# A change to a kernel

A Trainium2 kernel in raw Bass for eight cores. Each change is traced through the code before it is run; then its result is given, and at the end why.

## The inputs

From the reference program:

~~~python
kernel_name = 'mk_recurrent_d1_jaxref_r8_6a5a20'
~~~

The reference program's inputs, by name, type and shape, before any split over the cores:

~~~text
L0_attn_hidden_states: float32 [4, 1024, 256]
L0_attn_Wq: float32 [256, 2048]
L0_attn_bq: float32 [2048]
L0_attn_Wcmp: float32 [256, 1]
L0_attn_bcmp: float32 [1]
L0_attn_Wk: float32 [256, 128]
L0_attn_bk: float32 [128]
L0_attn_Wv: float32 [256, 128]
L0_attn_bv: float32 [128]
L0_attn_Wlk: float32 [256, 2048]
L0_attn_blk: float32 [2048]
L0_attn_Wlv: float32 [256, 2048]
L0_attn_blv: float32 [2048]
L0_attn_qn_w: float32 [128]
L0_attn_kn_w: float32 [128]
L0_attn_Wo: float32 [2048, 256]
L0_attn_bo: float32 [256]
L0_ffn_W1: float32 [1024, 256]
L0_ffn_W2: float32 [256, 1024]
L0_ffn_W3: float32 [1024, 256]
~~~

## The kernel

This version passes the check below. Parts that the changes do not touch are left out, as marked.

~~~python
from contextlib import ExitStack
import concourse.bass as bass
from concourse import mybir
F32, F16, BF16 = mybir.dt.float32, mybir.dt.float16, mybir.dt.bfloat16
ALU, ACT, AX = mybir.AluOpType, mybir.ActivationFunctionType, mybir.AxisListType
B, S, HID, NH, D, FF = 4, 1024, 256, 16, 128, 1024
CORES = 8
PARTS = CORES // B
P = 128
RATIO, TOPK = 4, 8
HALF = D // 4
ROT = 2 * HALF
KC = HID // P
NT = S // P
OWN = S // PARTS
QT = OWN // P
KVR = OWN + P
KT = KVR // P
KV0 = S - KVR
C = S // RATIO
# ... lines 21 to 23 left out
W = 512
TILES = NH * QT
HG = W // D
NG = NH // HG
QUADS = NG * QT
KEY, QRY = 0, 1
LAG_EXP, LAG_SEL, LAG_SCALE, LAG_TURN, LAG_PV = 1, 2, 3, 4, 5
# ... lines 31 to 36 left out
def layout(parts):
    at, out = 0, {}
    for name, width in parts:
        out[name] = (at, at + width)
        at += width
    return out, at
SM, SM_COLS = layout((("kw", D), ("qw", D), ("kws", ROT), ("qws", ROT), ("wcmp", HID), ("bcmp", 1), ("bk", D),
                      ("wkv", KC * 2 * D), ("bv", D), ("bo", HID), ("bvt", NH)))
CS, CS_COLS = layout((("ident", P), ("group", CT), ("had", P)))
BF, BF_COLS = layout((("ident", P), ("mask_l", 2 * 2 * P), ("mask_s", QT * C)))
ET = C // P
TAB_K, TAB_E, TAB_Q = 0, KT, KT + ET
TAB = KT + ET + QT
# ... lines 50 to 55 left out
        else:
            out += [(KEY, g, t + 1, QT * q - 4)]
        out += [(QRY, g, t, QT * q - 2)]
    return out
CHAIN = chain()
UNIT = {c[0:3]: n for n, c in enumerate(CHAIN)}
# ... lines 62 to 84 stand in the diff
    for m in jobs:
        jobs[m].sort(key=lambda j: (j[0] != TURN, j[0], j[1]))
# ... lines 87 to 92 stand in the diff
PLACE = {j: n for n, j in enumerate(ORDER)}
def units_at(task, m):
    return [n for n, c in enumerate(CHAIN) if c[3] - AHEAD[task] == m]
def program(nc, x, xown, wqkv, qkb, wo, w1t, w3t, w2t, small, consts, spread, tables, masks, out):
    ctx = ExitStack()
    with ctx:
# ... lines 99 to 102 left out
        def sem(name):
            return ctx.enter_context(nc.semaphore(name))
# ... lines 105 to 113 left out
        sml = sb("sml", [P, SM_COLS], F32)
# ... lines 115 to 119 left out
        ones_f = sb("ones_f", [P, P], F32)
# ... lines 121 to 126 left out
        bvh = sb("bvh", [P, NH], F32)
# ... lines 128 to 130 left out
        YB, SB, FB, RB = 3, 2, 4, 4
# ... lines 132 to 137 left out
        QB = 3
# ... lines 139 to 147 left out
        def scrap(name, rows=P):
            where, parts = (early_wof, early) if name in early else (early_w2f, also)
            return where[0:rows, parts[name][0]:parts[name][1]]
        xrow = scrap("x").rearrange("p (t h) -> p t h", t=NT)
        angles = scrap("tables").rearrange("p (t a d) -> p t a d", t=KT + ET, a=3)
        c_dot, c_lg = scrap("dot").rearrange("p (b h) -> p b h", b=2), scrap("lg")
# ... lines 154 to 173 left out
        f_a, f_g = (sml[:, SM["wkv"][0] + n * HID:SM["wkv"][0] + (n + 1) * HID] for n in range(2))
        def par(name, rows=slice(0, P)):
            a, b = SM[name]
            return sml[rows, a:b]
# ... lines 178 to 181 left out
        wkv = par("wkv").rearrange("p (k d) -> p k d", k=KC)
        def over_heads(row, n=HG):
            return row.rearrange("p (o d) -> p o d", o=1).broadcast_to([P, n, row.shape[1]])
        def per_head(col, n=HG, width=D):
            return col.rearrange("p (h o) -> p h o", o=1).broadcast_to([P, n, width])
        J = [bank("proj0"), bank("proj1"), bank("proj2")]
        SC = [bank("score0"), bank("score1")]
# ... lines 189 to 194 stand in the diff
        w_in = [sem("wq_in"), sem("wk_in"), sem("wv_in")]
        b_in = [sem("b_in0"), sem("b_in1")]
        w2_in, wo_in, xr_in, o_out = sem("w2_in"), sem("wo_in"), sem("xr_in"), sem("o_out")
        stage_in = [sem("stage_in%d" % i) for i in range(2)]
        set_done, tabk_ready, tabq_ready = sem("set_done"), sem("tabk_ready"), sem("tabq_ready")
        had_step, had_done = sem("had_step"), sem("had_done")
        stage_hi, stage_lo, bv_done = sem("stage_hi"), sem("stage_lo"), sem("bv_done")
        ln_stats, ln_aggr, ln_log, ln_rstd, xn_rows = (
            sem("ln_stats"), sem("ln_aggr"), sem("ln_log"), sem("ln_rstd"), sem("xn_rows"))
        xt_done, xth_done, xtl_done = sem("xt_done"), sem("xth_done"), sem("xtl_done")
        lg_done, lt_done, c_step, lw_sub, lw_exp, lw_done, wt_done, bd_done, ent_done, ent_copied = (
            sem("lg_done"), sem("lt_done"), sem("c_step"), sem("lw_sub"), sem("lw_exp"), sem("lw_done"),
            sem("wt_done"), sem("bd_done"), sem("ent_done"), sem("ent_copied"))
        ckv_done, ck_sq, ck_log, ck_rstd, ck_step, ck_turned, ckh_done, comp_done = (
            sem("ckv_done"), sem("ck_sq"), sem("ck_log"), sem("ck_rstd"), sem("ck_step"), sem("ck_turned"),
            sem("ckh_done"), sem("comp_done"))
        w_hi = [sem("wq_hi"), sem("wk_hi"), sem("wv_hi")]
        w_lo = [sem("wq_lo"), sem("wk_lo"), sem("wv_lo")]
        proj_done, biased, squared, summed = sem("proj_done"), sem("biased"), sem("squared"), sem("summed")
        fac_log, fac_done, q_negated = sem("fac_log"), sem("fac_done"), sem("q_negated")
        rot_parts, rotated, k_scaled = sem("rot_parts"), sem("rotated"), sem("k_scaled")
        hi_done, lo_done, v_done = sem("hi_done"), sem("lo_done"), sem("v_done")
        scores_done, scores_used, top8_done, locmax_done, max_done, exp_done = (
            sem("scores_done"), sem("scores_used"), sem("top8_done"), sem("locmax_done"), sem("max_done"),
            sem("exp_done"))
        sum_sel, den_done, sel_done, p_ready, turned, pt_ready, pv_done, ctx_done = (
            sem("sum_sel"), sem("den_done"), sem("sel_done"), sem("p_ready"), sem("turned"), sem("pt_ready"),
            sem("pv_done"), sem("ctx_done"))
        th_done, gate_done, hid_done = sem("th_done"), sem("gate_done"), sem("hid_done")
# ... lines 224 to 238 left out
        GROUPS = ((3, 4, 5, 6), (7,), (0, 1, 2))
# ... lines 240 to 248 left out
        CONTEXT_AFTER = {q * HG + HG - 1: q for q in range(QUADS)}
        paced = {nc.vector.engine: sem("dve_paced"), nc.gpsimd.engine: sem("pool_paced")}
# ... lines 251 to 254 left out
        def _(sp):
            def load_rows(n):
                a, b = ROWS[n]
                sp.dma_start(xrow[:, a:b, :],
                             x[a * P:b * P, :].rearrange("(t p) h -> p t h", p=P)).then_inc(x_in[n], 16)
            def load_weights(g, a):
                if g:
                    sp.wait_ge(w_lo[a], KC * g)
                sp.dma_start(wst[:, a, :, :].rearrange("p k d -> p (k d)"),
                             wqkv[g * P:g * P + P, a * KC * W:(a + 1) * KC * W]).then_inc(w_in[a], 16)
            def load_biases(g):
                if g >= 2:
                    sp.wait_ge(biased, UNIT[QRY, g - 2, QT - 1] + 1)
                sp.dma_start(qkb_in[:, g % 2, :, :].rearrange("p a d -> p (a d)"),
                             qkb[g * P:g * P + P, :]).then_inc(b_in[g % 2], 16)
# ... lines 270 to 288 stand in the diff
            load_weights(1, 0)
            sp.wait_ge(stage_lo, SCH)
            sp.dma_start(stg[0][:, :], w2t).then_inc(w2_in, 16)
            sp.wait_ge(ent_done, 2)
            sp.dma_start(wof[:, :, :].rearrange("p h d -> p (h d)"), wo).then_inc(wo_in, 16)
            load_weights(1, 2)
            for g in range(2, NG):
                load_biases(g)
                for a in (1, 0, 2):
                    load_weights(g, a)
            sp.wait_ge(had_step, 6)
            sp.dma_start(xio[:, :, :], xown.rearrange("(t p) h -> p t h", p=P)).then_inc(xr_in, 16)
            for t in range(QT):
                sp.wait_ge(tile_done, t + 1)
                sp.dma_start(out[t * P:t * P + P, :], xio[:, t, :]).then_inc(o_out, 16)
            sp.wait_ge(o_out, 16 * QT)
        @block.gpsimd
        def _(pool):
            def weights_low(g, a, k):
                pool.wait_ge(w_hi[a], g * KC + k + 1)
                pool.tensor_tensor(wcl[:, g % 2, a, k, :], wst[:, a, k, :], wch[:, g % 2, a, k, :],
                                   ALU.subtract).then_inc(w_lo[a], 1)
            def rotate(n):
                kind, _, j, _ = CHAIN[n]
                tab = (TAB_Q if kind == QRY else TAB_K) + j
                if n < len(UNIT):
                    pool.wait_ge(tabq_ready if kind == QRY else tabk_ready, 3)
                pool.wait_ge(biased, n + 1)
                if n >= RB:
                    pool.wait_ge(proj_done, PLACE[TURN, n - RB] + 1)
# ... lines 319 to 329 left out
            def k_scale(n):
                pool.wait_ge(fac_done, n + 1)
                pool.wait_ge(rotated, n + 1)
                to = rot[:, n % RB, :, :]
                pool.tensor_tensor(to, to, per_head(rk[:, n % FB, :]), ALU.mult).then_inc(k_scaled, 1)
            def scale(m):
# ... lines 336 to 354 left out
            def hadamard_stage(n, minus):
# ... lines 356 to 366 left out
                else:
                    pool.tensor_tensor(o[:, :, 0, :], a[:, :, 0, :], a[:, :, 1, :], ALU.add).then_inc(had_step, 1)
            def rope_tables(first, of, count, w, ws, done):
                at = slice(first, first + count)
                four = [P, count, 2, HALF]
                flat = "p t a d -> p t (a d)"
                def by_row(name):
                    return par(name)[:, 0:ROT].rearrange("p (o a d) -> p o a d", o=1, a=2).broadcast_to(four)
                cos = angles[:, of:of + count, 0:1, :].broadcast_to(four)
                pool.tensor_tensor(tabc[:, at, 0:ROT].rearrange("p t (a d) -> p t a d", a=2), cos, by_row(w),
                                   ALU.mult).then_inc(done, 1)
                pool.tensor_tensor(tabs[:, at, :].rearrange("p t (a d) -> p t a d", a=2), angles[:, of:of + count, 1:3, :],
                                   by_row(ws), ALU.mult).then_inc(done, 1)
            pool.memset(eps_c[:, 0:1], LN_EPS)
            pool.memset(eps_c[:, 1:2], RMS_EPS)
            pool.memset(eps_c[:, 2:3], RMS_EPS * D).then_inc(set_done, 1)
            pool.memset(ones_f[:, :], 1.0).then_inc(set_done, 1)
            pool.memset(prob[:, :, :], 0.0).then_inc(set_done, 1)
            for k in range(KC):
                weights_low(0, 1, k)
# ... lines 387 to 396 stand in the diff
                    if CHAIN[n][0] == KEY:
                        k_scale(n)
                for n in units_at("rotate", m):
# ... lines 400 to 406 stand in the diff
                if m in BUTTERFLY_STEPS:
                    hadamard_stage(*divmod(BUTTERFLY_STEPS.index(m), 2))
                if m in BASE_STEPS:
                    base(BASE_STEPS.index(m))
        @block.scalar
        def _(act):
            def weights_high(g, a, k):
                act.wait_ge(w_in[a], 16 * (g + 1))
                if g >= 2:
                    last = PLACE[VAL, (g - 1) * KT - 1] if a == 2 else PLACE[PROJ, UNIT[(QRY, KEY)[a], g - 2, (QT - 1, KT - 1)[a]]]
                    act.wait_ge(proj_done, last + 1)
                act.activation(wch[:, g % 2, a, k, :], wst[:, a, k, :], ACT.Copy).then_inc(w_hi[a], 1)
            def squares(n):
                act.wait_ge(biased, n + 1)
                if n >= SB:
                    act.wait_ge(summed, n - SB + 1)
                act.activation(sq[:, n % SB, :, :].rearrange("p h d -> p (h d)"),
                               y[:, n % YB, :, :].rearrange("p h d -> p (h d)"), ACT.Square).then_inc(squared, 1)
            def v_rows(n):
                act.wait_ge(proj_done, PLACE[VAL, n] + 1)
                g, j = divmod(n, KT)
                if g:
                    act.wait_ge(pv_done, keys_before(g, j))
                act.activation(vf[:, j, :, :].rearrange("p h d -> p (h d)"), bank_of(VAL, n)[:, :],
                               ACT.Copy).then_inc(v_done, 1)
            def factors(n):
                kind, g, t, _ = CHAIN[n]
                act.wait_ge(summed, n + 1)
                if kind == QRY:
                    at = (g * QT + t) % QB
                    first, to = nrq[:, at, :], rq[:, at, :]
                    act.activation(first, ss[:, n % FB, :], ACT.Ln, bias=eps_c[:, 2:3]).then_inc(fac_log, 1)
                else:
                    first = to = rk[:, n % FB, :]
                    act.activation(first, ss[:, n % FB, :], ACT.Ln, bias=eps_c[:, 1:2], scale=1.0 / D).then_inc(fac_log, 1)
                act.wait_ge(fac_log, n + 1)
                act.activation(to, first, EXP, scale=-0.5).then_inc(fac_done, 1)
            def q_negate(n):
                _, g, t, _ = CHAIN[n]
                at = (g * QT + t) % QB
                act.wait_ge(fac_done, n + 1)
                act.activation(nrq[:, at, :], rq[:, at, :], ACT.Copy, scale=-1.0).then_inc(q_negated, 1)
            def high(n):
                kind, g, j, _ = CHAIN[n]
                act.wait_ge(proj_done, PLACE[TURN, n] + 1)
                if kind == QRY:
                    q = g * QT + j
                    if q >= 2:
                        act.wait_ge(scores_done, (q - 1) * HG)
                    to = qh[:, q % 2, :, :]
                else:
                    if g:
                        act.wait_ge(scores_done, keys_before(g, j))
                    to = kh[:, :, j * P:j * P + P]
                act.activation(to, bank_of(TURN, n)[:, :].rearrange("p (h d) -> p h d", h=HG), ACT.Copy).then_inc(hi_done, 1)
            def exps(m):
# ... lines 463 to 465 left out
                act.activation(es[:, i, 0:ns], SC[i][:, 0:ns], EXP, bias=nm[:, i, 0:1],
                               scale=rq[:, q % QB, h:h + 1]).then_inc(scores_used, 1)
                act.activation(prob[:, h, C:W], sloc[:, i, :], EXP, bias=nm[:, i, 1:2],
                               scale=rq[:, q % QB, h:h + 1], accum_out=den[:, i, 1:2]).then_inc(exp_done, 1)
            def scale(m):
# ... lines 471 to 473 left out
                act.activation(prob[:, h, 0:ns], prob[:, h, 0:ns], ACT.Copy,
                               scale=rden[:, h, 0:1]).then_inc(psc_ready, 1)
# ... lines 476 to 516 left out
            def rows_high(n):
# ... lines 518 to 520 left out
                act.activation(xnh[:, k, cols], (SC, T)[g][k][:, 0:cols.stop - cols.start],
                               ACT.Copy).then_inc(xth_done, 1)
            def block_exp():
                act.wait_ge(lw_sub, 1)
                act.activation(c_lw[:, :, :], c_lw[:, :, :], EXP).then_inc(lw_exp, 1)
            def copy_entries():
                act.wait_ge(ent_done, 2)
                act.activation(c_ent[:, :, :].rearrange("p k c -> p (k c)"), T[1][:, :],
                               ACT.Copy).then_inc(ent_copied, 1)
            def compressed_squares():
                act.wait_ge(ck_step, 1)
                act.activation(scrap("sq"), scrap("y"), ACT.Square).then_inc(ck_sq, 1)
            def compressed_norms():
                act.wait_ge(ck_step, 3)
                act.activation(c_r[:, :], c_s[:, :], ACT.Ln, bias=eps_c[:, 1:2], scale=1.0 / D).then_inc(ck_log, 1)
                act.wait_ge(ck_log, 1)
                act.activation(c_r[:, :], c_r[:, :], EXP, scale=-0.5).then_inc(ck_rstd, 1)
            def compressed_high():
                act.wait_ge(ck_turned, 1)
                act.activation(ckh[:, :], T[0][:, 0:C], ACT.Copy).then_inc(ckh_done, 1)
            def plain_columns(first, count, w, done):
                act.activation(tabc[:, first:first + count, ROT:D], over_heads(par(w)[:, ROT:D], count),
                               ACT.Copy).then_inc(done, 1)
            act.wait_ge(set_done, 2)
            act.preload_act_table_set(LOG_EXP)
            norm_factors(0)
            for k in range(KC):
                weights_high(0, 1, k)
            rows_high(0)
# ... lines 550 to 575 stand in the diff
                        v_rows(n)
                    elif kind == TURN:
# ... lines 578 to 590 stand in the diff
                    if CHAIN[n][0] == QRY:
                        q_negate(n)
                if (n := PREP.get(m)) is not None:
                    staged_high(n)
                if 0 <= m - LAG_TURN < TILES:
                    turned_rows(m - LAG_TURN)
        @block.vector
        def _(dve):
            def add_bias(n):
                kind, g, j, _ = CHAIN[n]
                dve.wait_ge(b_in[g % 2], 16 * (g // 2 + 1))
                dve.wait_ge(proj_done, PLACE[PROJ, n] + 1)
                if n >= YB:
                    dve.wait_ge(squared, n - YB + 1)
                    dve.wait_ge(rotated, n - YB + 1)
                dve.tensor_tensor(y[:, n % YB, :, :].rearrange("p h d -> p (h d)"), bank_of(PROJ, n)[:, :],
                                  qkb_in[:, g % 2, int(kind == KEY), :], ALU.add).then_inc(biased, 1)
            def sum_squares(n):
                dve.wait_ge(squared, n + 1)
                dve.tensor_reduce(ss[:, n % FB, :], sq[:, n % SB, :, :], AX.X, ALU.add).then_inc(summed, 1)
            def low(n):
                kind, g, j, _ = CHAIN[n]
                dve.wait_ge(hi_done, n + 1)
                if kind == QRY:
                    q = g * QT + j
                    h, l = qh[:, q % 2, :, :], ql[:, q % 2, :, :]
                else:
                    h, l = kh[:, :, j * P:j * P + P], kl[:, :, j * P:j * P + P]
                dve.tensor_tensor(l, bank_of(TURN, n)[:, :].rearrange("p (h d) -> p h d", h=HG), h,
                                  ALU.subtract).then_inc(lo_done, 1)
# ... lines 621 to 645 left out
            def shift(m):
                (q, _, _, h), i = split_tile(m), m % 2
                dve.wait_ge(locmax_done, m + 1)
                dve.tensor_scalar(nm[:, i, :], st[:, i, 0:9:8], 0.1 * NEG, nrq[:, q % QB, h:h + 1], ALU.max,
                                  ALU.mult).then_inc(max_done, 1)
            def select(m):
# ... lines 652 to 654 left out
                dve.scalar_tensor_tensor(prob[:, h, 0:ns], marked[:, i, 0:ns], 0.5 * PICKED, es[:, i, 0:ns],
                                         ALU.is_ge, ALU.mult, accum_out=den[:, i, 0:1]).then_inc(sum_sel, 1)
            def guard(m):
                i = m % 2
                dve.wait_ge(sum_sel, m + 1)
                dve.tensor_scalar(den[:, i, :], den[:, i, :], DEN_MIN, 2.0, ALU.max, ALU.mult).then_inc(den_done, 1)
            def factors(m):
                dve.wait_ge(den_done, m + 1)
                dve.reciprocal(rden[:, m % HG, :], den[:, m % 2, :]).then_inc(sel_done, 1)
            def row_statistics(n):
                dve.wait_ge(x_in[n], 16)
                for t in GROUPS[n]:
                    dve.bn_stats(lns[:, t, :], xrow[:, t, :]).then_inc(ln_stats, 1)
                dve.wait_ge(ln_stats, sum(len(g) for g in GROUPS[:n + 1]))
                by_itself(dve)
                for t in GROUPS[n]:
                    dve.bn_aggr(lnm[:, t, :], lns[:, t, :]).then_inc(ln_aggr, 1)
            def normalise_rows(n):
                dve.wait_ge(ln_rstd, n + 1)
                for t in GROUPS[n]:
                    dve.tensor_scalar(xrow[:, t, :], xrow[:, t, :], lnm[:, t, 0:1], lnr[:, t:t + 1], ALU.subtract,
                                      ALU.mult).then_inc(xn_rows, 1)
            def rows_low(n):
                g, k = divmod(n, KC)
                dve.wait_ge(xth_done, n + 1)
# ... lines 680 to 692 stand in the diff
                return v.rearrange("c (o t) -> c o t", o=1).broadcast_to([CT, RATIO, NT])
            def logits_less_maxima():
                dve.wait_ge(lt_done, 1)
                dve.tensor_scalar(c_lw[:, :, :].rearrange("c r t -> c (r t)"), X[0:CT, LG], par("bcmp", slice(0, CT)),
                                  None, ALU.add).then_inc(c_step, 1)
                dve.wait_ge(c_step, 1)
                dve.tensor_reduce(c_gm[:, :], by_entry, AX.X, ALU.max).then_inc(c_step, 1)
                dve.wait_ge(c_step, 2)
                dve.tensor_tensor(c_lw[:, :, :], c_lw[:, :, :], over_block(c_gm[:, :]),
                                  ALU.subtract).then_inc(lw_sub, 1)
            def block_weights():
                dve.wait_ge(lw_exp, 1)
                dve.tensor_reduce(c_gs[:, :], by_entry, AX.X, ALU.add).then_inc(c_step, 1)
                dve.wait_ge(c_step, 3)
                dve.reciprocal(c_gr[:, :], c_gs[:, :]).then_inc(c_step, 1)
                dve.wait_ge(c_step, 4)
                dve.tensor_tensor(c_lw[:, :, :], c_lw[:, :, :], over_block(c_gr[:, :]), ALU.mult).then_inc(lw_done, 1)
            def block_diagonal():
                dve.wait_ge(wt_done, 1)
                dve.tensor_tensor(c_bd[:, :, :], X[:, WT].rearrange("p (t o) -> p t o", o=1).broadcast_to([P, NT, CT]),
                                  cst("group").rearrange("p (o c) -> p o c", o=1).broadcast_to([P, NT, CT]),
                                  ALU.mult).then_inc(bd_done, 1)
            ends = slice(KVR, TAB)
# ... lines 716 to 721 stand in the diff
                                  ALU.add).then_inc(ck_step, 1)
            def rotate_entries():
                dve.wait_ge(ck_sq, 1)
                dve.tensor_reduce(c_s[:, :], c_sq[:, :, :], AX.X, ALU.add).then_inc(ck_step, 1)
                dve.wait_ge(tabk_ready, 3)
                dve.tensor_tensor(c_t1[:, :, :], c_y[:, :, :], tabc[:, TAB_E:TAB_E + ET, :], ALU.mult).then_inc(ck_step, 1)
                pairs = "p e (a d) -> p e a d"
                halves = c_y[:, :, 0:ROT].rearrange(pairs, a=2)
                dve.tensor_tensor(c_t2[:, :, :].rearrange(pairs, a=2), halves[:, :, ::-1, :],
                                  tabs[:, TAB_E:TAB_E + ET, :].rearrange(pairs, a=2), ALU.mult).then_inc(ck_step, 1)
                dve.wait_ge(ck_step, 5)
                dve.tensor_tensor(c_t1[:, :, 0:ROT], c_t1[:, :, 0:ROT], c_t2[:, :, :], ALU.add).then_inc(ck_step, 1)
                dve.wait_ge(ck_rstd, 1)
                dve.wait_ge(ck_step, 6)
                dve.tensor_tensor(c_t1[:, :, :], c_t1[:, :, :], per_head(c_r[:, :], ET), ALU.mult).then_inc(ck_step, 1)
            def compressed_low():
                dve.wait_ge(ckh_done, 1)
                dve.tensor_tensor(ckl[:, :], T[0][:, 0:C], ckh[:, :], ALU.subtract).then_inc(comp_done, 1)
            def hidden(n):
                bank_ = bank_of(FFU, n)
# ... lines 742 to 744 left out
                dve.tensor_tensor(f_a[:, :], f_th[:, n % 2, :], bank_[:, 0:HW], ALU.mult).then_inc(gate_done, 1)
                dve.wait_ge(gate_done, n + 1)
                if n >= FC and n % FC == 0:
                    dve.wait_ge(proj_done, PLACE[DOWN, n // FC * HT - 1] + 1)
                dve.tensor_tensor(hid[:, n % FC, :], f_a[:, :], bank_[:, HW:2 * HW], ALU.mult).then_inc(hid_done, 1)
            def gating(t):
                dve.wait_ge(fth_done, t + 1)
                dve.scalar_tensor_tensor(gate[:, t, :], bank_of(DOWN, t)[:, 0:HID], FWHT_SCALE, f_g[:, :], ALU.mult,
                                         ALU.mult).then_inc(y_done, 1)
            def attention_sum(n):
# ... lines 755 to 758 left out
                before = sums[:, t, :] if g else par("bo")
                dve.tensor_tensor(sums[:, t, :], bank_of(WOUT, n)[:, 0:HID], before, ALU.add).then_inc(s_done, 1)
            def last_share(t):
# ... lines 762 to 764 left out
                dve.tensor_tensor(f_z[:, t, :], bank_of(WOUT, n)[:, 0:HID], gate[:, t, :], ALU.mult).then_inc(s_done, 1)
            def result(t):
                dve.wait_ge(s_done, (NG - 1) * QT + t + 1)
                dve.wait_ge(base_done, t + 1)
                dve.tensor_tensor(xio[:, t, :], f_z[:, t, :], xio[:, t, :], ALU.add).then_inc(tile_done, 1)
            row_statistics(0)
# ... lines 771 to 783 stand in the diff
                if new:
                    top8(m)
                if sel:
                    guard(m - LAG_SEL)
                if new:
                    mark(m)
                if sel:
# ... lines 791 to 802 stand in the diff
                    elif kind == TURN:
                        low(n)
                    elif kind in (FFU, DOWN):
                        {FFU: hidden, DOWN: gating}[kind](n)
                    elif kind == WOUT:
                        if n < (NG - 1) * QT:
                            attention_sum(n)
# ... lines 810 to 822 stand in the diff
                    context(q)
        @block.tensor
        def _(pe):
            def split_product(out_, lhs, rhs, start, stop):
                pairs = ((lhs[0], rhs[0]), (lhs[0], rhs[1]), (lhs[1], rhs[0]))
                for n, (l, r) in enumerate(pairs):
                    ins = pe.matmul(out_, l, r, start=start and n == 0, stop=stop and n == 2)
                return ins
            def project(n):
                kind, g, j, _ = CHAIN[n]
                bank_ = turn_of(PROJ, n)
                a, tile = (1, j) if kind == KEY else (0, j + 1)
                if g == 0:
                    pe.wait_ge(xtl_done, 2 * KC if tile == KT - 1 else KC)
                pe.wait_ge(w_lo[a], KC * (g + 1))
                rows = slice(tile * P, tile * P + P)
                for k in range(KC):
                    ins = split_product(bank_[:, :], (xnh[:, k, rows], xnl[:, k, rows]),
                                        (wch[:, g % 2, a, k, :], wcl[:, g % 2, a, k, :]), k == 0, k == KC - 1)
                ins.then_inc(proj_done, 1)
            def project_values(n):
                g, j = divmod(n, KT)
# ... lines 845 to 851 left out
            def turn_heads(n):
                kind, g, j, _ = CHAIN[n]
                bank_ = turn_of(TURN, n)
                if kind == KEY:
                    pe.wait_ge(k_scaled, k_count(g, j))
                else:
                    pe.wait_ge(rotated, n + 1)
                for h in range(HG):
                    ins = pe.matmul(bank_[:, h * P:h * P + P], rot[:, n % RB, h, :], ident, start=(h == 0),
                                    stop=(h == HG - 1), is_transpose=True)
                ins.then_inc(proj_done, 1)
            def scores(m):
                (q, g, t, h), i = split_tile(m), m % 2
                ns = sparse_cols(t)
                if h == 0:
                    pe.wait_ge(lo_done, UNIT[QRY, g, t] + 1)
                if m >= 2:
                    pe.wait_ge(scores_used, m - 1)
                qs = (qh[:, q % 2, h, :], ql[:, q % 2, h, :])
                split_product(SC[i][:, 0:ns], qs, (ckh[:, 0:ns], ckl[:, 0:ns]), True, False)
                pe.matmul(SC[i][:, 0:ns], identb[:, :], mask_s[:, t, 0:ns], start=False, stop=True)
                keys = slice(t * P, t * P + 2 * P)
                split_product(SC[i][:, C:W], qs, (kh[:, h, keys], kl[:, h, keys]), True, True).then_inc(scores_done, 1)
# ... lines 875 to 885 left out
            def values(m):
# ... lines 887 to 892 left out
                jobs = (cvf[:, 0, :], cvf[:, 1, :], vf[:, t, h, :], vf[:, t + 1, h, :])
# ... lines 894 to 898 left out
            def turn_rows(n):
                g, k = divmod(n, KC)
                pe.wait_ge(xn_rows, sum(len(q) for q in GROUPS[:g + 1]))
# ... lines 902 to 904 left out
            def turn_logits():
                pe.wait_ge(lg_done, NT)
                for r in range(RATIO):
                    ins = pe.matmul(X[0:CT, r * NT:r * NT + NT], cs[:, CS["ident"][0] + r:CS["ident"][1]:RATIO],
                                    c_lg[:, :], start=True, stop=True)
                ins.then_inc(lt_done, 1)
            def weights_by_row():
                pe.wait_ge(spread_in, 16)
                pe.wait_ge(lw_done, 1)
                for r in range(RATIO):
                    ins = pe.matmul(X[:, WT], c_spread[:, r * P:r * P + P], c_lw[:, r, :], start=(r == 0),
                                    stop=(r == RATIO - 1))
                ins.then_inc(wt_done, 1)
            def entries(tiles):
                pe.wait_ge(bd_done, 1)
                for t in tiles:
                    for k in range(KC):
                        a = k * C + t * CT
                        ins = pe.matmul(T[1][:, a:a + CT], xrow[:, t, k * P:k * P + P], c_bd[:, t, :], start=True,
                                        stop=True)
# ... lines 925 to 930 stand in the diff
                                        start=(k == 0), stop=(k == KC - 1))
                ins.then_inc(ckv_done, 1)
            def turn_compressed():
                pe.wait_ge(ck_step, 7)
                for e in range(ET):
                    ins = pe.matmul(T[0][:, e * P:e * P + P], c_t1[:, e, :], ident, start=(e == 0), stop=(e == ET - 1),
                                    is_transpose=True)
                ins.then_inc(ck_turned, 1)
            def turn_of(kind, n):
                place = PLACE[kind, n]
                if place >= len(J):
                    before, k = ORDER[place - len(J)]
                    done = {PROJ: biased, TURN: lo_done, VAL: v_done, HAD: had_done, FFU: hid_done, DOWN: y_done,
# ... lines 944 to 946 left out
            def hadamard(n):
                bank_ = turn_of(HAD, n)
# ... lines 949 to 963 left out
            def down(t):
                bank_ = turn_of(DOWN, t)
# ... lines 966 to 971 left out
            def attention_out(q):
                bank_ = turn_of(WOUT, q)
                pe.wait_ge(ctx_done, q + 1)
                if q == 0:
                    pe.wait_ge(wo_in, 16)
                for h in range(HG):
# ... lines 978 to 1015 stand in the diff
                    turn(m - LAG_TURN)
                if 0 <= m + 1 < TILES:
                    scores(m + 1)
def shape_constants(part):
    import numpy as np
# ... lines 1021 to 1023 left out
    where = np.concatenate([rows[KV0:], rows[RATIO - 1::RATIO]]).astype(f4)
    ang = (where[:, None] * inv[None, :]).astype(f4).astype(np.float64)
    cos, sin = np.cos(ang), np.sin(ang)
    tables = np.stack([cos, -sin, sin], 1).astype(f4).reshape(KT + ET, P, 3 * HALF).transpose(1, 0, 2).reshape(P, -1)
# ... lines 1028 to 1055 left out
def kernel(**inputs):
# ... lines 1057 to 1066 left out
    wkv = np.stack([a("Wk").reshape(KC, P, D), a("Wv").reshape(KC, P, D)], 2).transpose(1, 0, 2, 3).reshape(P, -1)
# ... lines 1068 to 1093 left out
~~~

## The check

Each version is built for the chip and then run in the instruction-level simulator with its race detector on. The run must end, and the outputs must be finite and agree with the reference within bounds. A version can fail by a data race, a semaphore race, a deadlock, NaN or inf, wrong values, a read of memory that it has not written, or a refusal by the build. The simulator fills memory that was never written with NaN and refuses most reads of bytes that still belong to an earlier tile.

## Change 1, to the kernel above

~~~diff
--- before.py
+++ after.py
@@ -62,23 +62,24 @@
 AHEAD = {"project": 5, "square": 4, "rotate": 4, "sum": 3, "factor": 2, "scale": 1, "turn": 0}
 VSTEP = (1, 2, 6, 10, 14)
 SPLIT_HI = {(0, 0): -12, (0, 1): -11, (1, 0): -14, (1, 1): -13, (2, 0): -6, (2, 1): -5}
-START, LAST = -10, TILES + LAG_PV + 1
+START, LAST = -1, TILES + LAG_PV + 1
 PROJ, TURN, VAL, HAD, FFU, DOWN, WOUT = range(7)
 HALVES = 2
 HW = OWN // HALVES
 HT = HW // P
-STEPS = {HAD: (22, 23, 24, 25), DOWN: (28, 32, 59, 62),
-         FFU: (3, 6, 9, 12, 15, 18, 21, 24, 34, 37, 40, 43, 46, 49, 52, 55),
+STEPS = {HAD: (24, 25, 26, 27), DOWN: (31, 33, 60, 62),
+         FFU: (8, 11, 14, 17, 20, 23, 26, 29, 36, 39, 42, 45, 48, 51, 54, 57),
          WOUT: tuple(QT * q + 10 for q in range(QUADS - 1)) + (LAST - 1,)}
-BUTTERFLY_STEPS = (5, 8, 11, 14, 17, 19)
+BUTTERFLY_STEPS = (9, 12, 15, 18, 20, 22)
 BASE_STEPS = (56, 57, 61, 64)
-PREP_STEPS = ((-8, -7, -6, -5), (-4, -3, -2, -1))
+PREP_STEPS = ((0, 1, 2, 3), (4, 5, 6, 7))
 WARM = 22
 def timetable():
     jobs = {m: [] for m in range(START, LAST)}
     for n, (_, _, _, ready) in enumerate(CHAIN):
-        jobs[ready].append((TURN, n))
-        jobs[ready - AHEAD["project"]].append((PROJ, n))
+        for kind, m in ((TURN, ready), (PROJ, ready - AHEAD["project"])):
+            if m >= 0:
+                jobs[m].append((kind, n))
     for g in range(NG):
         for j in range(KT):
             jobs[g * QT * HG + VSTEP[j]].append((VAL, g * KT + j))
@@ -87,6 +88,7 @@
     for kind, steps in STEPS.items():
         for n, m in enumerate(steps):
             jobs[m].append((kind, n))
+    jobs[START] = [(PROJ, 0), (PROJ, 1), (PROJ, 2), (TURN, 0), (TURN, 1), (PROJ, 3), (TURN, 2), (PROJ, 4), (PROJ, 5)]
     return jobs
 JOBS = timetable()
 ORDER = [j for m in sorted(JOBS) for j in JOBS[m]]
@@ -189,6 +191,7 @@
         T = [bank("turn0"), bank("turn1")]
         X = bank("context")
         LG, WT = slice(0, RATIO * NT), slice(RATIO * NT, RATIO * NT + NT)
+        late_in = sem("late_in")
         consts_in, small_in, tables_in, spread_in, masks_in = (
             sem("consts_in"), sem("small_in"), sem("tables_in"), sem("spread_in"), sem("masks_in"))
         x_in = [sem("x_in0"), sem("x_in1"), sem("x_in2")]
@@ -270,19 +273,21 @@
             def load_staged(n):
                 src, _, _, buf = STAGED[n]
                 sp.dma_start(stg[buf][:, :], src).then_inc(stage_in[n], 16)
+            late = SM["wkv"][0]
             load_rows(0)
             sp.dma_start(cs[:, :], consts).then_inc(consts_in, 16)
+            load_weights(0, 1)
             load_rows(1)
             load_rows(2)
-            load_weights(0, 1)
+            sp.dma_start(sml[:, 0:late], small[:, 0:late]).then_inc(small_in, 16)
             sp.dma_start(scrap("tables"), tables).then_inc(tables_in, 16)
-            sp.dma_start(sml[:, :], small).then_inc(small_in, 16)
             load_biases(0)
             load_weights(0, 0)
             sp.dma_start(c_spread, spread).then_inc(spread_in, 16)
-            load_staged(0)
+            sp.dma_start(sml[:, late:SM_COLS], small[:, late:SM_COLS]).then_inc(late_in, 16)
             sp.dma_start(mask_words[:, :], masks).then_inc(masks_in, 16)
             load_weights(0, 2)
+            load_staged(0)
             load_staged(1)
             load_biases(1)
             load_weights(1, 1)
@@ -387,10 +392,20 @@
             pool.wait_ge(tables_in, 16)
             pool.wait_ge(small_in, 16)
             rope_tables(TAB_K, 0, KT + ET, "kw", "kws", tabk_ready)
+            rotate(0)
             for k in range(KC):
                 weights_low(0, 0, k)
+            rotate(1)
+            k_scale(0)
             rope_tables(TAB_Q, 1, QT, "qw", "qws", tabq_ready)
-            for m in range(START, LAST):
+            k_scale(1)
+            rotate(2)
+            rotate(3)
+            k_scale(3)
+            for k in range(KC):
+                weights_low(0, 2, k)
+            rotate(4)
+            for m in range(LAST):
                 if 0 <= m - LAG_SCALE < TILES:
                     scale(m - LAG_SCALE)
                 for n in units_at("scale", m):
@@ -400,7 +415,7 @@
                     rotate(n)
                 for (a, k), at in SPLIT_HI.items():
                     for g in range(NG):
-                        if (g or a == 2) and m == g * QT * HG + at + 1:
+                        if g and m == g * QT * HG + at + 1:
                             weights_low(g, a, k)
                 if (n := PREP.get(m)) is not None:
                     staged_low(n)
@@ -550,26 +565,45 @@
             rows_high(1)
             norm_factors(1)
             norm_factors(2)
+            act.wait_ge(small_in, 16)
+            plain_columns(TAB_K, KT + ET, "kw", tabk_ready)
+            squares(0)
+            for k in range(KC):
+                weights_high(0, 0, k)
             rows_high(2)
             rows_high(3)
-            act.wait_ge(small_in, 16)
-            plain_columns(TAB_K, KT + ET, "kw", tabk_ready)
+            squares(1)
+            plain_columns(TAB_Q, QT, "qw", tabq_ready)
+            factors(0)
+            block_exp()
+            factors(1)
+            act.wait_ge(late_in, 16)
+            act.activation(bvh[:, :], par("bvt"), ACT.Copy, scale=0.5).then_inc(bv_done, 1)
+            squares(2)
+            copy_entries()
+            high(0)
+            factors(2)
+            compressed_squares()
+            high(1)
+            compressed_norms()
+            squares(3)
+            q_negate(2)
             for k in range(KC):
-                weights_high(0, 0, k)
-            plain_columns(TAB_Q, QT, "qw", tabq_ready)
-            act.activation(bvh[:, :], par("bvt"), ACT.Copy, scale=0.5).then_inc(bv_done, 1)
-            for m in range(START, LAST):
+                weights_high(0, 2, k)
+            compressed_high()
+            factors(3)
+            high(2)
+            squares(4)
+            for m in range(LAST):
                 if 0 <= m - LAG_SCALE < TILES:
                     scale(m - LAG_SCALE)
                 if 0 <= m - LAG_EXP < TILES:
                     exps(m - LAG_EXP)
-                if m == -9:
-                    block_exp()
                 for n in units_at("factor", m):
                     factors(n)
                 for (a, k), at in SPLIT_HI.items():
                     for g in range(NG):
-                        if (g or a == 2) and m == g * QT * HG + at:
+                        if g and m == g * QT * HG + at:
                             weights_high(g, a, k)
                 for kind, n in JOBS[m]:
                     if kind == VAL:
@@ -578,13 +612,6 @@
                         high(n)
                     elif kind in (HAD, FFU, DOWN):
                         {HAD: hadamard_rows, FFU: hidden_gate, DOWN: output_gate}[kind](n)
-                if m == -6:
-                    copy_entries()
-                    compressed_squares()
-                if m == -5:
-                    compressed_norms()
-                if m == -4:
-                    compressed_high()
                 for n in units_at("square", m):
                     squares(n)
                 for n in units_at("factor", m):
@@ -680,13 +707,14 @@
                 cols = slice(0, W) if g == 0 else slice(W, KVR)
                 dve.tensor_tensor(xnl[:, k, cols], (SC, T)[g][k][:, 0:cols.stop - cols.start], xnh[:, k, cols],
                                   ALU.subtract).then_inc(xtl_done, 1)
-            def row_logits():
+            def row_logits(first, last):
                 dve.wait_ge(small_in, 16)
-                dve.wait_ge(xn_rows, NT)
-                for t in range(NT):
-                    if t >= 2:
-                        dve.wait_ge(lg_done, t - 1)
-                    dve.tensor_tensor_reduce(c_dot[:, t % 2, :], xrow[:, t, :], par("wcmp"), 1.0, 0.0, ALU.mult, ALU.add,
+                dve.wait_ge(xn_rows, last)
+                for n in range(first, last):
+                    t = (n + GROUPS[0][0]) % NT
+                    if n >= 2:
+                        dve.wait_ge(lg_done, n - 1)
+                    dve.tensor_tensor_reduce(c_dot[:, n % 2, :], xrow[:, t, :], par("wcmp"), 1.0, 0.0, ALU.mult, ALU.add,
                                              c_lg[:, t:t + 1]).then_inc(lg_done, 1)
             by_entry = c_lw[:, :, :].rearrange("c r t -> c t r")
             def over_block(v):
@@ -716,6 +744,7 @@
             two = "p a b -> p (a b)"
             def compressed_rows():
                 dve.wait_ge(ckv_done, 1)
+                dve.wait_ge(late_in, 16)
                 rows = SC[0][:, :].rearrange("p (e d) -> p e d", e=ET)
                 dve.tensor_tensor(c_y[:, :, :], rows[:, :, 0:D], over_heads(par("bk"), ET), ALU.add).then_inc(ck_step, 1)
                 dve.tensor_tensor(cvf[:, :, :], rows[:, :, D:2 * D], over_heads(par("bv"), ET),
@@ -771,13 +800,36 @@
             normalise_rows(0)
             row_statistics(1)
             row_statistics(2)
+            row_logits(0, 2)
             rows_low(0)
             rows_low(1)
             normalise_rows(1)
             normalise_rows(2)
+            add_bias(0)
+            row_logits(2, 5)
+            add_bias(1)
+            row_logits(5, NT)
             rows_low(2)
             rows_low(3)
-            for m in range(START, LAST):
+            sum_squares(0)
+            logits_less_maxima()
+            sum_squares(1)
+            block_weights()
+            add_bias(2)
+            block_diagonal()
+            low(0)
+            sum_squares(2)
+            compressed_rows()
+            low(1)
+            rotate_entries()
+            add_bias(3)
+            compressed_low()
+            low(2)
+            sum_squares(3)
+            add_bias(4)
+            sum_squares(4)
+            add_bias(5)
+            for m in range(LAST):
                 sel, new = 0 <= m - LAG_SEL < TILES, 0 <= m < TILES
                 if sel:
                     select(m - LAG_SEL)
@@ -791,12 +843,6 @@
                     factors(m - LAG_SEL)
                 if new:
                     shift(m)
-                if m == -9:
-                    block_weights()
-                if m == -8:
-                    block_diagonal()
-                if m == -6:
-                    compressed_rows()
                 for kind, n in JOBS[m]:
                     if kind == PROJ:
                         add_bias(n)
@@ -810,13 +856,6 @@
                         else:
                             last_share(n % QT)
                             result(n % QT)
-                if m == -10:
-                    row_logits()
-                    logits_less_maxima()
-                if m == -5:
-                    rotate_entries()
-                if m == -4:
-                    compressed_low()
                 for n in units_at("sum", m):
                     sum_squares(n)
                 if (q := CONTEXT_AFTER.get(m - LAG_PV)) is not None:
@@ -925,6 +964,7 @@
                 ins.then_inc(ent_done, 1)
             def compressed_rows():
                 pe.wait_ge(ent_copied, 1)
+                pe.wait_ge(late_in, 16)
                 for e in range(ET):
                     for k in range(KC):
                         ins = pe.matmul(SC[0][:, e * 2 * D:(e + 1) * 2 * D], c_ent[:, k, e * P:e * P + P], wkv[:, k, :],
@@ -978,38 +1018,41 @@
                     ins = pe.matmul(bank_[:, 0:HID], ctx_f[:, q % 2, h, :], wof[:, q // QT * HG + h, :], start=(h == 0),
                                     stop=(h == HG - 1))
                 ins.then_inc(proj_done, 1)
-            def keep_warm(n):
+            def keep_warm(n, where=SC[1]):
                 for _ in range(n):
-                    pe.matmul(SC[1][:, 0:P], ones_f[:, :], ones_f[:, :], start=True, stop=True)
+                    pe.matmul(where[:, 0:P], ones_f[:, :], ones_f[:, :], start=True, stop=True)
             pe.wait_ge(set_done, 2)
             keep_warm(WARM)
             pe.wait_ge(consts_in, 16)
             for n in range(KC):
                 turn_rows(n)
-            pe.wait_ge(xtl_done, KC)
-            keep_warm(3)
+            keep_warm(10, T[1])
+            pe.wait_ge(set_done, 3)
+            project(0)
+            project(1)
             for n in range(KC, 2 * KC):
                 turn_rows(n)
-            pe.wait_ge(set_done, 3)
-            for m in range(START, LAST):
-                if m == -1:
-                    pe.wait_ge(comp_done, 1)
-                    pe.wait_ge(masks_in, 16)
+            turn_logits()
+            keep_warm(3)
+            weights_by_row()
+            project(2)
+            entries(range(0, NT // 2))
+            entries(range(NT // 2, NT))
+            turn_heads(0)
+            compressed_rows()
+            turn_heads(1)
+            project(3)
+            turn_compressed()
+            turn_heads(2)
+            project(4)
+            project(5)
+            pe.wait_ge(comp_done, 1)
+            pe.wait_ge(masks_in, 16)
+            scores(0)
+            for m in range(LAST):
                 for kind, n in JOBS[m]:
                     {PROJ: project, TURN: turn_heads, VAL: project_values, HAD: hadamard, FFU: up, DOWN: down,
                      WOUT: attention_out}[kind](n)
-                if m == -10:
-                    turn_logits()
-                if m == -9:
-                    weights_by_row()
-                if m == -8:
-                    entries(range(0, NT // 2))
-                if m == -7:
-                    entries(range(NT // 2, NT))
-                if m == -6:
-                    compressed_rows()
-                if m == -4:
-                    turn_compressed()
                 if 0 <= m - LAG_PV < TILES:
                     values(m - LAG_PV)
                 if 0 <= m - LAG_TURN < TILES:
~~~

### Trace

1. Hunks in order.
- Constants: `START` goes from -10 to -1. `STEPS`, `BUTTERFLY_STEPS` and `PREP_STEPS` move later. Jobs with negative steps give way to a fixed `jobs[START]` of nine, which sets the J bank rotation and the `proj_done` counts.
- New semaphore `late_in`.
- SP: `small` is split at `late = SM["wkv"][0]`, and loads are reordered.
- Pool: a straight prologue of `rotate`, `k_scale`, `rope_tables` and `weights_low(0, 2, k)`, then `range(LAST)`.
- ACT: a straight prologue of squares, factors, high and the compressed steps.
- DVE: `row_logits(first, last)` in rotated tile order, a `late_in` wait, and a straight prologue.
- PE: a `late_in` wait, `keep_warm` into T[1], a straight prologue and an explicit `scores(0)`.

2. Geometry: QT = 4, KT = 5, NT = 8, HG = 4, TILES = 64. From the chain, unit 2 is the first query, unit 3 a key ready at 0, unit 4 a query ready at 2, unit 5 a key ready at 4, unit 6 a query ready at 6. Does the prologue cover just what the loop drops? Project is 5 ahead: units 0 to 5. Turn: 0 to 2. Square and rotate, 4 ahead: 0 to 4. Sum, 3 ahead: 0 to 4. Factor, 2 ahead: 0 to 3. Key scale: 0, 1, 3. All match, and none is repeated from m = 0.

3. Does the PE follow `ORDER`? `jobs[START]` is P0 P1 P2 T0 T1 P3 T2 P4 P5, and the PE issues exactly that, so `proj_done` is 4 after `turn_heads(0)`, 5 after T1, 6 after P3 and 7 after T2. The counts agree.

4. Are late columns read before their DMA? The early part holds kw to bk. `wkv` on PE follows `late_in`, `bv` on DVE follows it, `bvt` on ACT follows it, and `bo` is read by DVE after its earlier wait. `base` is not printed. The printed readers are covered.

5. `row_logits`: n = 0, 1 give tiles 3, 4 with `xn_rows` at 2. n = 2..4 give tiles 5, 6, 7 with 5. n = 5..7 give tiles 0, 1, 2 with 8. Normalisation runs in group order 3, 4, 5, 6, 7, 0, 1, 2, so every tile is ready. The c_dot slot n % 2 is protected by `lg_done >= n - 1`.

6. PSUM reuse. `keep_warm(10, T[1])` precedes `turn_rows` into T[1] on the same PE, and the Trainium skill's TensorE page says matmuls complete in program order. `keep_warm(3)` into SC[1] comes after `project(0)`, whose `xtl_done >= 2` covers the `rows_low(1)` read. `entries` into T[1] waits for `bd_done`, issued by DVE after `rows_low(3)`. These close.

7. Timetable moves: FFU 8 at step 36 follows DOWN 1 at 33, so the hid wait is met. Staging ends at 7 and `up` starts at 8, while Pool's step 7 needs nothing of PE's step 8. No cycle shows there.

8. Do the four straight prologues interlock without a cycle? First part: `project(0)` needs `xtl_done` 2 and `w_lo[1]` 2, both earlier on their engines. `add_bias(0)` releases `squares(0)`, then `rows_high(2)`, then `rows_low(2)`. `sum_squares(0)` gives summed 1 and `logits_less_maxima` follows `turn_logits`. ACT runs `factors(0)` and `block_exp`, and DVE `sum_squares(1)` (summed 2) and `block_weights`. This part advances.

9. Middle: PE `weights_by_row`, `project(2)`; DVE `add_bias(2)` (biased 3), `block_diagonal`; PE `entries`; ACT `squares(2)`, `copy_entries`. Pool's `k_scale(0)` allows `turn_heads(0)`, ACT `high(0)` gives hi_done 1, and DVE `low(0)` and `sum_squares(2)` give summed 3. ACT `factors(2)` needs summed 3: met. PE `compressed_rows` lets DVE's run, then `compressed_squares`, `high(1)` (hi_done 2), `low(1)`, `rotate_entries` with `compressed_norms`. PE `project(3)` needs biased 3; DVE `add_bias(3)` gives biased 4. ck_step reaches 7 and PE `turn_compressed` runs.

10. Last part on ACT: `squares(3)` needs biased 4 and summed >= 2, met. `q_negate(2)` needs fac_done 3, met. `weights_high(0, 2, k)` needs only the load. `compressed_high` follows `ck_turned`. The printed order is then `factors(3)`, `high(2)`, `squares(4)`.

11. Last part on DVE: `compressed_low()`, then `low(2)`, `sum_squares(3)`, `add_bias(4)`. Which comes first across the pair?
- ACT `factors(3)` begins with `act.wait_ge(summed, n + 1)`, so summed >= 4. Only `sum_squares` increments it in the printed lines, one each; units 0, 1, 2 have given 3. The fourth is `sum_squares(3)`.
- DVE reaches `sum_squares(3)` after `low(2)`, which begins with `dve.wait_ge(hi_done, n + 1)`, so hi_done >= 3.
- hi_done is 2 after `high(0)` and `high(1)`. The third comes from `high(2)`, which ACT holds behind `factors(3)`.

12. Can anything break that? Each engine's waits stand in its own instruction stream, so `high(2)` cannot pass the wait of `factors(3)`, nor `sum_squares(3)` that of `low(2)`. The DVE also defines a `factors(m)`, on `den_done`, but the ACT prologue calls ACT's own, with `summed`. No other engine raises `summed` or `hi_done` in the shown code. ACT waits for summed 4 at value 3, and DVE for hi_done 3 at value 2, for ever. PE then stands in `project(5)` or its `comp_done`/`scores(0)` waits: `scores(0)` needs lo_done 3, which `low(2)` never gives. Pool stands at `k_scale(3)`, needing fac_done 4.

13. Did the old code avoid it? Unit 3's sum was at step -3 and its factor at -2; unit 2's turn, at -2, came after the sum on DVE. The new hand order puts the sum after `low(2)` while ACT keeps the factor before `high(2)`.

14. Forecast: banks, late columns and logits close, and no data fault was found ahead of the stop. The cycle between ACT `factors(3)` and DVE `low(2)` depends on no timing, so every schedule should stop in the prologue before any output is stored.

Verdict before the run: it deadlocks (chance of passing: 2 in 100).

### Result

The version deadlocked.

~~~text
DeadlockException: Deadlock detected!
simulate(): machine quiescent with 24 timeline(s) still parked — deadlock:
  core 0 I-160: parked on SemWait { wait: SyncWait { sync_type: semaphore, id: 165, ant_name: Some("fac_done"), wait_mode: sem_ge_imm, wait_value: Some(4), wait_reg: None }, receive_overhead_ns: 8 }
  core 0 I-2110: parked on SemWait { wait: SyncWait { sync_type: semaphore, id: 170, ant_name: Some("hi_done"), wait_mode: sem_ge_imm, wait_value: Some(3), wait_reg: None }, receive_overhead_ns: 7 }
  core 0 I-3734: parked on SemWait { wait: SyncWait { sync_type: semaphore, id: 171, ant_name: Some("lo_done"), wait_mode: sem_ge_imm, wait_value: Some(3), wait_reg: None }, receive_overhead_ns: 29 }
[cut]
~~~

## Trying a fix

Steps 11 and 12 hold: I-2110 is `low(2)` (`hi_done` 3), I-3734 `scores(0)` (`lo_done` 3), I-160 Pool's `k_scale(3)` (`fac_done` 4); ACT's `summed` wait falls in the cut part. `sum_squares(3)` must precede `low(2)`; that keeps ACT's new order and frees `k_scale(3)` sooner.

~~~diff
--- before.py
+++ after.py
@@ -825,6 +825,6 @@
             add_bias(3)
             compressed_low()
+            sum_squares(3)
             low(2)
-            sum_squares(3)
             add_bias(4)
             sum_squares(4)
~~~

`squares(3)` stands before `factors(3)` on ACT and needs only `biased` 4 and `summed` 2, so `sum_squares(3)` can run and give `summed` 4. Then `factors(3)`, `high(2)`, `low(2)` and `add_bias(4)` follow, and the latter releases `squares(4)` and Pool's `rotate(4)`. No count changes and the `sq` slot stays guarded. The remaining risk is a fault further on, in the moved timetable or in left-out lines such as `base`, which the deadlock hid. Chance of passing: 82 in 100.

The patched version passed the check.

The pass confirms that the swap cures the deadlock and that the cycle hid no second fault; it was not run on a chip. It adds no wait, but `low(2)`, which `scores(0)` waits for, now stands behind `sum_squares(3)`. Issuing ACT's `high(2)` before `factors(3)` would also break this cycle by the printed waits. "frees `k_scale(3)` sooner" is not shown: no run timed it, and the order only puts `factors(3)` ahead of `high(2)`.

## Why change 1 failed

The deciding rule comes from the code: each engine's waits hold its later instructions, so no cycle of two or more engines may form in which each keeps the next one's producer behind its own wait. Before the change, the engines' step loops followed one timetable, which put unit 3's sum on DVE (step -3) ahead of unit 2's turn (step -2). A chip would be expected to hang too (not run); the Trainium skill's debugging page lists unsatisfiable semaphore waits as a cause of hangs.

The trace in hindsight. The trace's forecast was right. Step 11 decided it, with 12 ruling out other increments. Step 12 leaves open at which of three waits PE stands; the printed lines and message I-3734 settle it. `project(5)` has place 8, so its bank's predecessor is place 5, `(PROJ, 3)`, whose `biased` 4 is already given. `comp_done` is also given, since `compressed_low()` precedes `low(2)`. PE stands at `scores(0)`. Step 2's unit numbers rest on partly left-out `chain()` lines, and step 7 on unprinted `FC` and staging lines; the patched version's pass is consistent with both and shows no further cycle in the simulator.

To carry over. When a step-driven loop is unrolled by hand into one straight list per engine, list every cross-engine wait with its producer and check that these waits, together with each engine's own order, close no cycle over two or more engines, here `factors(3)` before `high(2)` against `low(2)` before `sum_squares(3)`.
